# A change to a kernel

A Trainium2 kernel in raw Bass. Each change is traced through the code before it is run; then its result is given, and at the end why.

## The inputs

From the reference program:

~~~python
kernel_name = 'mk_hybrid_d1_jaxref_r4_156df9'
~~~

The reference program's inputs, by name, type and shape:

~~~text
L0_attn_a_x: float32 [2, 2048, 256]
L0_attn_a_Wq: float32 [16, 256, 16]
L0_attn_a_Wk: float32 [16, 256, 16]
L0_attn_a_Wv: float32 [16, 256, 16]
L0_attn_b_in_proj_w: float32 [8, 1024, 256]
L0_attn_b_conv_w: float32 [8, 512, 1, 4]
L0_attn_b_conv_b: float32 [8, 512]
L0_attn_b_out_proj_w: float32 [8, 256, 512]
L0_attn_b_router_w1: float32 [128, 256]
L0_attn_b_router_w2: float32 [8, 128]
L0_ffn_weight: float32 [256, 256]
~~~

## The kernel

This version passes the check below. Parts that the changes do not touch are left out, as marked.

~~~python
from contextlib import ExitStack
import numpy as np
import concourse.bass as bass
from concourse import mybir
F32 = mybir.dt.float32
F32R = mybir.dt.float32r
BF16 = mybir.dt.bfloat16
ALU = mybir.AluOpType
ACT = mybir.ActivationFunctionType
AX = mybir.AxisListType
P = 128
BATCH, SEQ, EMB = 2, 2048, 256
TOK = BATCH * SEQ
TILES = TOK // P
SBLK = TOK // 512
KC = EMB // P
HEADS, DH = 16, 16
GRP = 4
NGRP = HEADS // GRP
QBLK = SEQ // 512
KTILES = SEQ // P
EXPERTS, INNER, TAPS, RH = 8, 512, 4, 128
CCH = INNER // P
EPS = 1e-5
SCORE_SCALE = float(DH) ** -0.5
NEG = -1e30
SPLIT_Q = (0, 0, 0, 1, 1, 2)
SPLIT_K = (0, 1, 2, 0, 1, 0)
QK_ROWS = DH * len(SPLIT_Q)
MAX_ROWS = 3 * GRP
S_ROWS = QK_ROWS + MAX_ROWS
class Chain:
    def __init__(self, eng, sem, base=0):
        self.eng, self.sem, self.base, self.n = eng, sem, base, 0
    def __call__(self, ins):
        ins.then_inc(self.sem, 1)
        self.n += 1
        self.eng.wait_ge(self.sem, self.base + self.n)
def pipeline(eng, step):
    with eng.Fori(0, SBLK // 2 - 2) as h:
        for j in range(2):
            step(h * 2 + j, j, 3)
    for i in range(SBLK - 4, SBLK):
        step(i, i % 2, SBLK - 1 - i)
class NormBuffers:
    def __init__(self, env, keep):
        sem = env["sem"]
        self.stats = keep("stats", [P, 2, 4, 6])
        self.mean, self.var, self.diff, self.shift = (keep(n, [P, 2, 4]) for n in ("mean", "var", "diff", "shift"))
        self.rstd, self.root, self.sq, self.hv = (keep(n, [P, 2, 4]) for n in ("rstd", "root", "sq", "hv"))
        self.values = {"eps": EPS, "half": 0.5, "quarter": 0.25, "per_emb": 1.0 / EMB, "minus_half": -0.5,
                       "three_halves": 1.5, "zero": 0.0}
        self.const = {n: keep("n_" + n, [P, 4]) for n in self.values}
        self.xn = keep("xn", [P, 2, 4, EMB])
        self.counted = sem("norm_counted")
        self.root_chain, self.root_done = sem("norm_root_chain"), sem("norm_root_done")
        self.normed, self.transposed, self.set = sem("norm_normed"), sem("norm_transposed"), sem("norm_set")
    def constants(self, pool):
        pool.sem_inc(self.root_done, 2)
        pool.sem_inc(self.normed, 2)
        for name, value in self.values.items():
            pool.memset(self.const[name][:], value).then_inc(self.set, 1)
        pool.wait_ge(self.set, len(self.values))
class Norm:
    def __init__(self, env, name, number, on_act=False):
        sem = env["sem"]
        self.env, self.res, self.b, self.base, self.on_act = env, env["res"], env["norm"], number * SBLK, on_act
        self.high_done_s, self.low_done_s = sem(name + "_n_high"), sem(name + "_n_low")
    def place(self, sb, ps, used=None, per=1, outputs=None):
        self.used, self.per, self.outputs = used, per, outputs
        if outputs is None:
            self.xt_hi = sb("xt_hi", [P, 2, KC, 512], F32R)
            self.xt_lo = sb("xt_lo", [P, 2, KC, 512], F32R)
        self.ps_t = ps("ps_t", [P, KC, 512])
    def hi(self, i, j):
        return self.xt_hi[:, j] if self.outputs is None else self.outputs[0][:, :, bass.ds(i * 512, 512)]
    def lo(self, i, j):
        return self.xt_lo[:, j] if self.outputs is None else self.outputs[1][:, :, bass.ds(i * 512, 512)]
    def moments(self, dve, i, j):
        dve.wait_ge(self.b.root_done, i + self.base + 1)
        for t in range(4):
            ins = dve.bn_stats(self.b.stats[:, j, t], self.res[:, i * 4 + t, :])
        ins.then_inc(self.b.counted, 1)
    def root_of(self, pool, i, j):
        s = self.b
        link = Chain(pool, s.root_chain, (i + self.base) * 9)
        c, st = s.const, s.stats[:, j]
        mean, var, diff, y, sq, hv = (b[:, j] for b in (s.mean, s.var, s.diff, s.root, s.sq, s.hv))
        rstd, shift = s.rstd[:, j], s.shift[:, j]
        pool.wait_ge(s.counted, i + self.base + 1)
        pool.wait_ge(s.normed, i + self.base + 1)
        pool.tensor_tensor(mean, st[:, :, 1], st[:, :, 4], ALU.add)
        pool.tensor_tensor(diff, st[:, :, 1], st[:, :, 4], ALU.subtract)
        link(pool.tensor_tensor(var, st[:, :, 2], st[:, :, 5], ALU.add))
        pool.tensor_tensor(mean, mean, c["half"][:], ALU.mult)
        pool.tensor_tensor(diff, diff, diff, ALU.mult)
        link(pool.tensor_tensor(var, var, c["per_emb"][:], ALU.mult))
        pool.tensor_tensor(diff, diff, c["quarter"][:], ALU.mult)
        link(pool.tensor_tensor(var, var, c["eps"][:], ALU.add))
        link(pool.tensor_tensor(var, var, diff, ALU.add))
        pool.tensor_tensor(hv, var, c["minus_half"][:], ALU.mult)
        link(pool.tensor_tensor(y, var, c["minus_half"][:], ALU.pow))
        link(pool.tensor_tensor(sq, y, y, ALU.mult))
        link(pool.tensor_tensor(sq, sq, hv, ALU.mult))
        link(pool.tensor_tensor(sq, sq, c["three_halves"][:], ALU.add))
        pool.tensor_tensor(shift, c["zero"][:], mean, ALU.subtract)
        link(pool.tensor_tensor(rstd, y, sq, ALU.mult))
        pool.tensor_tensor(shift, shift, rstd, ALU.mult).then_inc(s.root_done, 1)
    def apply(self, eng, i, j, on_act=False):
        s = self.b
        eng.wait_ge(s.root_done, i + self.base + 1 + 2)
        eng.wait_ge(s.transposed, i + self.base + 1)
        for t in range(4):
            out, x, rstd = s.xn[:, j, t], self.res[:, i * 4 + t, :], s.rstd[:, j, t:t + 1]
            if on_act:
                ins = eng.activation(out, x, ACT.Identity, bias=s.shift[:, j, t:t + 1], scale=rstd)
            else:
                ins = eng.tensor_scalar(out, x, s.mean[:, j, t:t + 1], rstd, ALU.subtract, ALU.mult)
        ins.then_inc(s.normed, 1)
    def begin(self, dve, ready):
        for i in range(2):
            ready(i)
            self.moments(dve, i, i)
        if not self.on_act:
            self.apply(dve, 0, 0)
        ready(2)
        self.moments(dve, 2, 0)
        if not self.on_act:
            self.apply(dve, 1, 1)
        self.low(dve, 0, 0)
    def begin_act(self, act):
        if self.on_act:
            self.apply(act, 0, 0, True)
            self.apply(act, 1, 1, True)
        self.high(act, 0, 0)
    def turn(self, pe, i, j):
        pe.wait_ge(self.b.normed, i + self.base + 1 + 2)
        pe.wait_ge(self.low_done_s, i + 1)
        for c in range(KC):
            for t in range(4):
                ins = pe.transpose(self.ps_t[:, c, t * P:(t + 1) * P], self.b.xn[:, j, t, c * P:(c + 1) * P],
                                   self.env["ident"][:])
        ins.then_inc(self.b.transposed, 1)
    def high(self, act, i, j):
        act.wait_ge(self.b.transposed, i + self.base + 1 + 2)
        if self.used is not None:
            act.wait_ge(self.used, (i + 1) * self.per)
        act.activation(self.hi(i, j), self.ps_t[:], ACT.Copy).then_inc(self.high_done_s, 1)
    def low(self, dve, i, j):
        dve.wait_ge(self.high_done_s, i + 1)
        dve.tensor_tensor(self.lo(i, j), self.ps_t[:], self.hi(i, j).bitcast(F32), ALU.subtract)\
           .then_inc(self.low_done_s, 1)
    def wait_parts(self, pe, i):
        pe.wait_ge(self.low_done_s, i + 1 + 1)
def load_rows(eng, env, qk_parts, b, g, t):
    buf, split = ((env["q"][b], SPLIT_Q), (env["k"][b], SPLIT_K))[t]
    for r, p in enumerate(split):
        src = qk_parts[t, p, bass.ts(g, GRP * DH), b * SEQ:(b + 1) * SEQ]
        eng.dma_start(buf[DH * r:DH * (r + 1)], src.rearrange("(j d) t -> d j t", d=DH))\
           .then_inc(env["qk_loaded"][b], 16)
def load_qk(sp, env, qk_parts, b, g):
    for t in range(2):
        load_rows(sp, env, qk_parts, b, g, t)
def phase_project(nc, env, consts, x, wq_t, wk_t, wv_t, wf_t, qk_parts):
    with ExitStack() as ctx:
        def sb(name, shape, dt=F32):
            return ctx.enter_context(nc.sbuf_tensor("pj_" + name, shape, dt))
        def ps(name, shape):
            return ctx.enter_context(nc.psum_tensor("pj_" + name, shape, F32))
        def sem(name):
            return env["sem"]("pj_" + name)
        res, v_all = env["res"], env["v_all"]
        part = sb("part", [P, 2, 4, 3, 512], BF16)
        w_raw = sb("w_raw", [P, 3, KC, EMB])
        w_hi = sb("w_hi", [P, 3, KC, EMB], F32R)
        w_lo = sb("w_lo", [P, 3, KC, EMB], F32R)
        rest = sb("rest", [P, 4, 512])
        ps_p = ps("ps_p", [P, 6, 512])
        f_raw, below = sb("f_raw", [P, KC, EMB]), sb("below", [P, KC, EMB])
        absum, abcopy, half, nhalf = (sb(n, [P, 1]) for n in ("absum", "abcopy", "half", "neg_half"))
        w_tern, scale = env["w_tern"], env["scale"]
        loaded_x = [sem(f"loaded_x{n}") for n in ("0", "1", "2", "_rest")]
        loaded_w, loaded_c = sem("loaded_w"), env["const_loaded"]
        w_hi_done, w_lo_done = sem("w_hi"), sem("w_lo")
        projected, first_done, rest_done, mid_done, low_done = (
            sem("projected"), sem("first"), sem("rest"), sem("mid"), sem("low"))
        norm = Norm(env, "pj", 0)
        norm.place(sb, ps, projected, 6)
        v_done, stored = sem("v_done"), env["stored"]
        f_loaded, f_summed, f_total, f_chain = sem("f_loaded"), sem("f_summed"), sem("f_total"), sem("f_chain")
        with nc.Block() as block:
            @block.sync
            def _(sp):
                for j in range(2):
                    sp.sem_inc(stored[j], 64)
                xv = x.rearrange("b (n p) d -> p (b n) d", p=P)
                def load_x(s):
                    sp.dma_start(res[:, 4 * s:4 * s + 4, :], xv[:, 4 * s:4 * s + 4, :]).then_inc(loaded_x[min(s, 3)], 16)
                load_x(0)
                for s, w in enumerate((wq_t, wk_t, wv_t)):
                    sp.dma_start(w_raw[:, s], w.rearrange("(c p) n -> p c n", p=P)).then_inc(loaded_w, 16)
                load_x(1)
                for name, (src, _, _) in consts.items():
                    sp.dma_start(env[name][:], src).then_inc(env["const_loaded"], 16)
                for s in range(2, SBLK):
                    load_x(s)
                sp.dma_start(f_raw[:], wf_t.rearrange("(c p) n -> p c n", p=P)).then_inc(f_loaded, 16)
                def step(i, p, left):
                    for j in range(4):
                        dst = qk_parts[j // 2, :, (j % 2) * P:(j % 2 + 1) * P, bass.ds(i * 512, 512)]
                        sp.wait_ge(low_done, i * 4 + j + 1 + 4)
                        sp.dma_start(dst.rearrange("a p t -> p a t"), part[:, p, j]).then_inc(stored[p], 16)
                    if left == SBLK // 2 - 3:
                        for j in range(2):
                            sp.wait_ge(stored[j], (SBLK // 2 // 2) * 64 + 64)
                        load_rows(sp, env, qk_parts, 0, 0, 0)
                pipeline(sp, step)
            @block.scalar
            def _(act):
                act.sem_inc(v_done, 2)
                act.wait_ge(loaded_w, 48)
                act.activation(w_hi[:], w_raw[:], ACT.Copy).then_inc(w_hi_done, 1)
                norm.begin_act(act)
                def step(i, p, left):
                    if left > 0:
                        norm.high(act, i + 1, 1 - p)
                    act.wait_ge(stored[p], (i - p) * 32 + 64)
                    for j in range(4):
                        act.wait_ge(projected, i * 6 + j + 1 + 12)
                        act.activation(part[:, p, j, 0], ps_p[:, j], ACT.Copy).then_inc(first_done, 1)
                    for j in range(2):
                        act.wait_ge(projected, i * 6 + j + 5 + 12)
                        act.activation(v_all[:, bass.ds(i * 4 + 2 * j, 2), :, :].rearrange("p a h d -> p (a h d)"),
                                       ps_p[:, 4 + j], ACT.Copy).then_inc(v_done, 1)
                    for j in range(4):
                        act.wait_ge(rest_done, i * 4 + j + 1 + 4)
                        act.activation(part[:, p, j, 1], rest[:, j], ACT.Copy).then_inc(mid_done, 1)
                    if left == SBLK // 2 - 3:
                        for j in range(2):
                            act.wait_ge(stored[j], (SBLK // 2 // 2) * 64 + 64)
                        load_rows(act, env, qk_parts, 0, 0, 1)
                pipeline(act, step)
            @block.gpsimd
            def _(pool):
                pool.sem_inc(low_done, 4)
                norm.b.constants(pool)
                for i in range(3):
                    norm.root_of(pool, i, i % 2)
                def step(i, p, left):
                    if left > 2:
                        norm.root_of(pool, i + 3, 1 - p)
                    for j in range(4):
                        pool.wait_ge(mid_done, i * 4 + j + 1)
                        pool.tensor_tensor(part[:, p, j, 2], rest[:, j], part[:, p, j, 1], ALU.subtract)\
                            .then_inc(low_done, 1)
                pipeline(pool, step)
            @block.vector
            def _(dve):
                dve.sem_inc(rest_done, 4)
                def ready(i):
                    dve.wait_ge(loaded_x[i], 16)
                    if i == 2:
                        dve.wait_ge(w_hi_done, 1)
                        dve.tensor_tensor(w_lo[:], w_raw[:], w_hi[:].bitcast(F32), ALU.subtract).then_inc(w_lo_done, 1)
                norm.begin(dve, ready)
                dve.wait_ge(loaded_x[3], 16 * (SBLK - 3))
                def step(i, p, left):
                    if left > 1:
                        norm.apply(dve, i + 2, p)
                    if left > 0:
                        norm.low(dve, i + 1, 1 - p)
                    for j in range(4):
                        dve.wait_ge(first_done, i * 4 + j + 1)
                        dve.wait_ge(low_done, i * 4 + j + 1)
                        dve.tensor_tensor(rest[:, j], ps_p[:, j], part[:, p, j, 0], ALU.subtract).then_inc(rest_done, 1)
                        if j == 1 and left > 2:
                            norm.moments(dve, i + 3, 1 - p)
                pipeline(dve, step)
                link = Chain(dve, f_chain)
                dve.wait_ge(f_loaded, 16)
                link(dve.tensor_reduce(absum[:], f_raw[:], AX.XY, ALU.add, apply_absolute_value=True))
                dve.tensor_copy(abcopy[:], absum[:]).then_inc(f_summed, 1)
                dve.wait_ge(f_total, 1)
                link(dve.tensor_scalar(scale[:], norm.ps_t[:, 0, 0:1], 1.0 / (EMB * EMB), EPS, ALU.mult, ALU.max))
                link(dve.tensor_scalar(half[:], scale[:], 0.5, None, ALU.mult))
                link(dve.tensor_scalar(nhalf[:], scale[:], -0.5, None, ALU.mult))
                link(dve.tensor_scalar(below[:], f_raw[:], nhalf[:, 0:1], None, ALU.is_lt))
                dve.scalar_tensor_tensor(out=w_tern[:], in0=f_raw[:], scalar=half[:, 0:1], in1=below[:],
                                         op0=ALU.is_gt, op1=ALU.subtract)
            @block.tensor
            def _(pe):
                pe.sem_inc(norm.low_done_s, 1)
                pe.sem_inc(norm.b.transposed, 2)
                pe.sem_inc(projected, 12)
                pe.wait_ge(loaded_c, env["const_dmas"] * 16)
                norm.turn(pe, 0, 0)
                pe.wait_ge(w_lo_done, 1)
                def step(i, p, left):
                    if left > 0:
                        norm.turn(pe, i + 1, 1 - p)
                    norm.wait_parts(pe, i)
                    hi, lo = norm.xt_hi[:, p], norm.xt_lo[:, p]
                    for j in range(4):
                        pe.wait_ge(rest_done, i * 4 + j + 1)
                        n = 0
                        for c in range(KC):
                            cols = slice((j % 2) * P, (j % 2 + 1) * P)
                            for a, b in ((w_hi, hi), (w_hi, lo), (w_lo, hi)):
                                ins = pe.matmul(ps_p[:, j], a[:, j // 2, c, cols], b[:, c],
                                                start=(n == 0), stop=(n == 3 * KC - 1))
                                n += 1
                        ins.then_inc(projected, 1)
                    for j in range(2):
                        pe.wait_ge(v_done, i * 2 + j + 1)
                        for t in range(2):
                            n = 0
                            tok = slice((2 * j + t) * P, (2 * j + t + 1) * P)
                            for c in range(KC):
                                for a, b in ((hi, w_hi), (lo, w_hi), (hi, w_lo)):
                                    ins = pe.matmul(ps_p[:, 4 + j, t * EMB:(t + 1) * EMB], a[:, c, tok], b[:, 2, c],
                                                    start=(n == 0), stop=(n == 3 * KC - 1))
                                    n += 1
                        ins.then_inc(projected, 1)
                pipeline(pe, step)
                pe.wait_ge(norm.low_done_s, SBLK + 1)
                pe.wait_ge(f_summed, 1)
                pe.matmul(norm.ps_t[:, 0, 0:1], env["ones"][:], abcopy[:], start=True, stop=True).then_inc(f_total, 1)
NORM_AHEAD = {66: [("moments", 0, 0)], 68: [("moments", 0, 1)], 70: [("apply", 0, 0)], 72: [("moments", 0, 2)],
              74: [("apply", 0, 1)]}
LEAD = 32
def attention_blocks():
    return [(b, q) for b in range(BATCH) for q in range(QBLK)]
def max_stream():
    out = []
    for b, q in attention_blocks():
        block = [("max", b, q, qt, pair, ch) for qt in range(4) for pair in range(GRP // 2) for ch in range(q + 1)]
        out += [(step, step is block[-1]) for step in block]
    return out
def with_lifts(stream):
    out, pending, wait = [], None, 0
    for step, last in stream:
        out.append(step)
        if pending:
            wait += 1
            if wait == 2:
                out.append(("lift",) + pending)
            elif wait == 3:
                out.append(("place",) + pending)
                pending = None
        if last:
            out.append(("negate",) + step[1:3])
            pending, wait = step[1:3], 0
    if pending:
        out += [("lift",) + pending, ("place",) + pending]
    return out
def attention_prologue():
    return with_lifts(max_stream()[:LEAD])
def attention_order(final):
    stream = max_stream()
    stream = with_lifts(stream[LEAD:] + ([] if final else stream[:LEAD]))
    tiles = [(b, q, u) for b, q in attention_blocks() for u in range(4 * (q + 1))]
    per_batch = len(tiles) // BATCH
    last_block = per_batch - 4 * QBLK
    early = 2 * per_batch + 4 - LEAD
    order = []
    at = made = 0
    for x, (b, q, u) in enumerate(tiles):
        y = x % per_batch + 1
        if y <= last_block:
            target = early * y // last_block
        else:
            target = early + (2 * per_batch - early) * (y - last_block) // (per_batch - last_block)
        target += (x // per_batch) * 2 * per_batch
        mine = []
        while at < len(stream) and (made < target or stream[at][0] != "max"):
            mine.append(stream[at])
            made += stream[at][0] == "max"
            at += 1
        cut = 1
        before = 2 if mine else 3
        order += [("score", b, q, u, h) for h in range(before)] + mine[:cut]
        if x:
            order.append(("value",) + tiles[x - 1])
        order += [("score", b, q, u, h) for h in range(before, GRP)]
        if x and tiles[x - 1][:2] != tiles[x][:2]:
            order.append(("copy",) + tiles[x - 1][:2])
        turn = x > 1 and tiles[x - 2][:2] != tiles[x - 1][:2]
        if turn:
            order.append(("turn",) + tiles[x - 2][:2])
        order += mine[cut:]
        if turn:
            order.append(("add",) + tiles[x - 2][:2])
        if final and x in NORM_AHEAD:
            order += NORM_AHEAD[x]
    order += [("value",) + tiles[-1], ("copy",) + tiles[-1][:2], ("turn",) + tiles[-1][:2], ("add",) + tiles[-1][:2]]
    return order
def phase_attention(nc, env, qk_parts, max_rows, following):
    with ExitStack() as ctx:
        def sb(name, shape, dt=F32):
            return ctx.enter_context(nc.sbuf_tensor("at_" + name, shape, dt))
        sem = env["sem"]
        ident, identb, mask_q, mask_k = env["ident"], env["identb"], env["mask_q"], env["mask_k"]
        res, v_all = env["res"], env["v_all"]
        env["k"].append(sb("k1", [S_ROWS, GRP, SEQ], BF16))
        env["q"].append(sb("q1", [S_ROWS, GRP, SEQ], BF16))
        kb, qb = env["k"], env["q"]
        vb = [sb(f"v{b}", [P, KTILES, GRP, 32]) for b in range(BATCH)]
        probs = sb("probs", [P, 2, GRP, 512])
        o_t = sb("o_t", [P, 512])
        mx = sb("mx", [P, 2, 4, GRP, QBLK])
        nm = sb("nm", [P, 4, GRP])
        nm_r = sb("nm_r", [P, 4, GRP])
        nm3 = sb("nm3", [P, 4, 3, GRP], BF16)
        zero = sb("zero", [P, 4, GRP])
        lift_row = sb("lift_row", [P, 512], BF16)
        rden = sb("rden", [P, 4, GRP])
        gain = sb("gain", [P, 4, GRP, DH])
        S_BANKS = 3
        ps_s = ctx.enter_context(nc.psum_tensor("at_ps_s", [P, S_BANKS, 512], F32))
        ps_m = ctx.enter_context(nc.psum_tensor("at_ps_m", [P, 2, 2, 512], F32))
        ps_o = ctx.enter_context(nc.psum_tensor("at_ps_o", [P, 512], F32))
        prologue, loop_order, final_order = attention_prologue(), attention_order(False), attention_order(True)
        kinds = [o[0] for o in loop_order]
        n_score, n_value, n_block = kinds.count("score"), kinds.count("value"), BATCH * QBLK
        SLOT_KINDS = ("max", "lift", "turn")
        n_pro = sum(o[0] in SLOT_KINDS for o in prologue)
        pro_lifts = sum(o[0] == "lift" for o in prologue)
        n_slot = sum(k in SLOT_KINDS for k in kinds)
        assert n_pro % 2 == 0 and n_slot % 2 == 0 and n_score % GRP == 0 and n_value % 2 == 0
        qk_loaded = env["qk_loaded"]
        v_copied = [sem(f"at_v_copied{b}") for b in range(BATCH)]
        rows_set, v_ones = sem("at_rows_set"), sem("at_v_ones")
        scored, exped, valued = sem("at_scored"), sem("at_exped"), sem("at_valued")
        slot_made, slot_read = sem("at_slot_made"), sem("at_slot_read")
        negated, nm_ready, lift_chain, placed = sem("at_negated"), sem("at_nm_ready"), sem("at_lift_chain"), sem("at_placed")
        o_copied, added, turn_chain = sem("at_o_copied"), sem("at_added"), sem("at_turn_chain")
        QK_DMAS = 2 * len(SPLIT_Q)
        slot_b = [ps_m[:, k, 0, 0:256].bitcast(BF16) for k in range(2)]
        def tiles_through(b, q):
            blocks = attention_blocks()
            return sum(4 * (x[1] + 1) for x in blocks[:blocks.index((b, q)) + 1])
        def item_end(b, g):
            return g * n_value - (BATCH - 1 - b) * (n_value // BATCH)
        with nc.Block() as block:
            @block.sync
            def _(sp):
                for j in range(2):
                    sp.wait_ge(env["stored"][j], (SBLK // 2 + 1) * 64)
                load_qk(sp, env, qk_parts, 1, 0)
                for b in range(BATCH):
                    sp.dma_start(kb[b][QK_ROWS:S_ROWS], max_rows).then_inc(rows_set, 16)
                with sp.Fori(1, NGRP) as g:
                    for b in range(BATCH):
                        sp.wait_ge(valued, item_end(b, g))
                        load_qk(sp, env, qk_parts, b, g)
            @block.gpsimd
            def _(pool):
# ... lines 458 to 462 left out
                def copy_v(b, g, t):
                    at = bass.ds(g * (GRP * DH) + (b * KTILES + t) * HEADS * DH, GRP * DH)
                    return pool.tensor_copy(vb[b][:, t, :, 0:DH], v_flat[:, at].rearrange("p (h d) -> p h d", h=GRP))
                def cut_max(n):
                    link = Chain(pool, lift_chain, n * 3)
                    pool.wait_ge(negated, n + 1)
                    link(pool.tensor_tensor(nm3[:, :, 0], nm[:], zero[:], ALU.add))
                    link(pool.tensor_tensor(nm_r[:], nm[:], nm3[:, :, 0], ALU.subtract))
                    link(pool.tensor_tensor(nm3[:, :, 1], nm_r[:], zero[:], ALU.add))
                    pool.tensor_tensor(nm3[:, :, 2], nm_r[:], nm3[:, :, 1], ALU.subtract).then_inc(nm_ready, 1)
# ... lines 473 to 477 left out
                def turn(g, order):
                    n_lift = v = 0
                    for step in order:
# ... lines 481 to 484 left out
                        elif kind == "value":
                            t, odd = divmod(v % (n_value // BATCH), 2)
                            if t < KTILES and odd and (order is loop_order or b == 0):
                                if t == 0:
                                    pool.wait_ge(valued, g * n_value + v)
# ... lines 490 to 499 left out
            def _(pe):
                def max_step(step, slot, g, ahead):
                    _, b, q, qt, pair, ch = step
                    if (qt, pair, ch) == (0, 0, 0) and q == 0:
                        pe.wait_ge(qk_loaded[b], (g + 1 + ahead) * QK_DMAS * 16)
                    diag = ch == q
# ... lines 506 to 515 left out
                def lift(slot, n):
                    pe.wait_ge(nm_ready, n + 1)
                    for qt in range(4):
                        ins = pe.transpose(slot_b[slot][QK_ROWS:S_ROWS, qt * P:(qt + 1) * P],
                                           nm3[:, qt].rearrange("p a h -> p (a h)"), identb[:])
                    ins.then_inc(slot_made, 1)
                pe.sem_inc(exped, 2)
                k = n_lift = 0
                for step in prologue:
                    if step[0] in SLOT_KINDS and k >= 2:
                        pe.wait_ge(slot_read, k - 1)
                    if step[0] == "max":
# ... lines 528 to 533 left out
                def turn(g, order):
                    s = k = v = n_lift = n_turn = 0
                    for step in order:
# ... lines 537 to 539 left out
                        if kind == "score":
                            u, h = step[3:]
                            if u == 0 and h == 0:
                                pe.wait_ge(placed, g * n_block + b * QBLK + q + 2)
                            pe.wait_ge(exped, g * n_score + max(s, min(s + 1, 2)))
# ... lines 545 to 556 left out
                        elif kind == "value":
                            u = step[3]
                            if u == 0 and q == 0:
                                pe.wait_ge(v_copied[b], g + 1)
                                pe.wait_ge(v_ones, BATCH + 1)
                            if u == 0 and (b or q):
                                pe.wait_ge(o_copied, g * n_block + b * QBLK + q)
                            pe.wait_ge(exped, g * n_score + GRP * (v + 1) + 2)
# ... lines 565 to 586 left out
            def _(act):
                def turn(g, order):
                    s = n = k = 0
                    turn_slot = 0
                    for step in order:
                        kind, b, q = step[:3]
                        if kind == "score":
                            u, h = step[3:]
                            act.wait_ge(scored, g * n_score + s + 1)
                            unit = s // GRP
                            if unit >= 2 and h == 0:
                                act.wait_ge(valued, g * n_value + unit - 1)
                            width = 512 - max(u - 4 * q, 0) * P
# ... lines 600 to 616 left out
                def max_step(step, slot, made):
                    _, b, q, qt, pair, ch = step
                    dve.wait_ge(slot_made, made + 1)
                    width = (qt + 1) * P if ch == q else 512
                    dve.tensor_reduce(mx[:, q % 2, qt, 2 * pair:2 * pair + 2, ch], ps_m[:, slot, :, 0:width],
                                      AX.X, ALU.max).then_inc(slot_read, 1)
                def negate(q, made):
                    dve.wait_ge(slot_read, made)
                    dve.tensor_reduce(nm[:], mx[:, q % 2, :, :, 0:q + 1], AX.X, ALU.max, negate=True)\
                       .then_inc(negated, 1)
                def fetch(slot, n, made):
                    dve.wait_ge(slot_made, made + 1)
                    dve.wait_ge(placed, n + 1)
                    dve.tensor_copy(lift_row[QK_ROWS:S_ROWS, :], slot_b[slot][QK_ROWS:S_ROWS, :]).then_inc(slot_read, 1)
                def place(b, q, made):
                    dve.wait_ge(slot_read, made)
                    dve.tensor_copy(qb[b][QK_ROWS:S_ROWS, :, q * 512:(q + 1) * 512],
                                    lift_row[QK_ROWS:S_ROWS, :].unsqueeze(1).to_broadcast([MAX_ROWS, GRP, 512]))\
                       .then_inc(placed, 1)
# ... lines 636 to 689 left out
def transposed_block(res, s):
    return res[:, bass.ts(s, 4), :].rearrange("p t d -> p (t d)").rearrange("p (c q) -> p c q", c=KC)
def phase_ffn(nc, env, name, norm, following=None, out=None):
    with ExitStack() as ctx:
        def sb(n, shape, dt=F32):
            return ctx.enter_context(nc.sbuf_tensor(f"{name}_{n}", shape, dt))
        def ps(n, shape):
            return ctx.enter_context(nc.psum_tensor(f"{name}_{n}", shape, F32))
        def sem(n):
            return env["sem"](f"{name}_{n}")
# ... lines 700 to 702 left out
        made, added = sem("made"), sem("added")
        turned, joined, stored = sem("turned"), sem("joined"), sem("stored")
        untranspose = following is None
        norm.place(sb, ps, made)
        with nc.Block() as block:
            @block.sync
            def _(sp):
                if out is not None:
                    ov = out.rearrange("b (n p) d -> p (b n) d", p=P)
                    with sp.Fori(0, SBLK) as s:
                        sp.wait_ge(added, s + 1 + 1)
                        sp.dma_start(ov[:, bass.ts(s, 4), :], res[:, bass.ts(s, 4), :]).then_inc(stored, 16)
                    sp.wait_ge(stored, SBLK * 16)
            @block.scalar
            def _(act):
# ... lines 718 to 724 left out
                def step(i, p, left):
                    if left > 0:
                        norm.high(act, i + 1, 1 - p)
                    if left > 1:
                        norm.apply(act, i + 2, p, True)
                    elif following:
                        following.apply(act, i + 2 - SBLK, p, True)
                pipeline(act, step)
            @block.gpsimd
            def _(pool):
                if untranspose:
                    for i in range(3):
                        norm.root_of(pool, i, i % 2)
                def step(i, p, left):
                    if left > 2:
                        norm.root_of(pool, i + 3, 1 - p)
                    elif following:
                        following.root_of(pool, i + 3 - SBLK, 1 - p)
                pipeline(pool, step)
# ... lines 744 to 746 left out
                def ready(i):
                    dve.wait_ge(joined, i + 1)
# ... lines 749 to 753 left out
                def step(i, p, left):
                    if left > 2:
                        norm.moments(dve, i + 3, 1 - p)
                    elif following:
                        dve.wait_ge(added, i + 3 - SBLK + 1 + 1)
                        following.moments(dve, i + 3 - SBLK, 1 - p)
                    if left > 0:
                        norm.low(dve, i + 1, 1 - p)
                    dve.wait_ge(made, i + 1 + 2)
                    r = res[:, bass.ds(i * 4, 4), :]
                    dve.scalar_tensor_tensor(out=r, in0=ps_f[:], scalar=scale[:, 0:1], in1=r,
                                             op0=ALU.mult, op1=ALU.add).then_inc(added, 1)
# ... lines 766 to 794 left out
WIN, WOUT = KC * 2 * INNER, CCH * EMB
PIECES = SBLK - 2
PIECE = (WIN + WOUT) // PIECES
def load_weights(sp, env, win_t, wout_t, e):
    w_raw = env["w_raw"]
    sp.dma_start(w_raw[:, 0:WIN].rearrange("p (c n) -> p c n", c=KC),
                 win_t[bass.ds(e, 1)].rearrange("a (c p) n -> p (a c) n", p=P)).then_inc(env["w_loaded"], 16)
    sp.dma_start(w_raw[:, WIN:].rearrange("p (c n) -> p c n", c=CCH),
                 wout_t[bass.ds(e, 1)].rearrange("a (c p) n -> p (a c) n", p=P)).then_inc(env["w_loaded"], 16)
def phase_router(nc, env, norm, w1_t, w2_t, win_t, wout_t):
    with ExitStack() as ctx:
        def sb(n, shape, dt=F32):
            return ctx.enter_context(nc.sbuf_tensor("rt_" + n, shape, dt))
        def ps(n, shape):
            return ctx.enter_context(nc.psum_tensor("rt_" + n, shape, F32))
        def sem(n):
            return env["sem"]("rt_" + n)
# ... lines 812 to 839 left out
            def _(sp):
                sp.dma_start(w1_raw[:], w1_t.rearrange("(c p) n -> p c n", p=P)).then_inc(loaded, 16)
                sp.dma_start(w2[:], w2_t).then_inc(loaded, 16)
                load_weights(sp, env, win_t, wout_t, 0)
            @block.gpsimd
            def _(pool):
                pool.iota(idx[:], pattern=[[0, TILES], [1, EXPERTS]], base=0, channel_multiplier=0,
                          allow_small_or_imprecise_dtypes=True).then_inc(idx_done, 1)
                def step(i, p, left):
                    if left > 2:
                        norm.root_of(pool, i + 3, 1 - p)
                pipeline(pool, step)
                pool.wait_ge(env["w_hi_done"], PIECES)
                pool.tensor_tensor(env["w_lo"][:, 0], env["w_raw"][:], env["w_hi"][:, 0].bitcast(F32), ALU.subtract)\
                    .then_inc(env["w_lo_done"], PIECES)
# ... lines 855 to 860 left out
                def move(i, p):
                    src = res[:].rearrange("p t d -> p (t d)")[:, bass.ds(i * (4 * EMB), 4 * EMB)]
                    act.activation(res_cur[:, p].rearrange("p t d -> p (t d)"), src, ACT.Copy).then_inc(moved, 1)
# ... lines 864 to 866 left out
                def step(i, p, left):
                    if left > 0:
                        norm.high(act, i + 1, 1 - p)
                    act.wait_ge(hidden, i + 1)
                    act.wait_ge(logit, i + 1)
                    act.wait_ge(turned, i + 2)
                    act.activation(rh[:, p], ps_r[:], ACT.Silu).then_inc(silu_done, 1)
                    if left > 0:
                        move(i + 1, 1 - p)
                    act.wait_ge(turned, i + 1 + 2)
                    act.activation(transposed_block(res, i), ps_b[:], ACT.Copy).then_inc(kept, 1)
# ... lines 878 to 888 left out
                def step(i, p, left):
                    if left > 1:
                        norm.apply(dve, i + 2, p)
                    if left > 2:
                        norm.moments(dve, i + 3, 1 - p)
                    if left > 0:
                        norm.low(dve, i + 1, 1 - p)
# ... lines 896 to 898 left out
                def wide(a):
                    return a[:].unsqueeze(2).to_broadcast([P, TILES, EXPERTS])
                def pick(out, top):
                    link(dve.tensor_reduce(top[:], lg[:], AX.X, ALU.max))
                    link(dve.tensor_tensor(out[:], lg[:], wide(top), ALU.not_equal))
                    link(dve.scalar_tensor_tensor(out=out[:], in0=out[:], scalar=float(EXPERTS), in1=idx[:],
                                                  op0=ALU.mult, op1=ALU.add))
                    link(dve.tensor_reduce(m2[:], out[:], AX.X, ALU.min))
                    link(dve.tensor_tensor(out[:], out[:], wide(m2), ALU.is_equal))
# ... lines 908 to 960 left out
def phase_mixture(nc, env, win_t, conv_w, conv_b, wout_t, comb_t, keep_hist):
    with ExitStack() as ctx:
        def sb(n, shape, dt=F32):
            return ctx.enter_context(nc.sbuf_tensor("mx_" + n, shape, dt))
        def ps(n, shape):
            return ctx.enter_context(nc.psum_tensor("mx_" + n, shape, F32))
        def sem(n):
            return env["sem"]("mx_" + n)
        res, ht_hi, ht_lo = env["res"], env["ht_hi"], env["ht_lo"]
        HIST = TAPS - 1
        ACT_BUFS = 4
# ... lines 972 to 985 left out
        def w_in(buf, par, c, col):
            at = c * 2 * INNER + col
            return buf[:, par, at:at + P]
        def w_out(buf, par, ch, half):
            at = WIN + ch * EMB + half * P
            return buf[:, par, at:at + P]
# ... lines 992 to 998 left out
        CH_E = SBLK * CCH
        def walk(eng):
            yield 0, 0, 0, 0, 0, None
            with eng.Fori(0, EXPERTS // 2) as pair:
                for par in range(2):
                    e = pair * 2 + par
                    if par:
                        yield 1, e, 0, 0, e * SBLK, 0
                    yield par, e, 1, 1, e * SBLK + 1, par
                    with eng.Fori(1, SBLK // 2) as half:
                        for j in range(2):
                            yield par, e, half * 2 + j, j, e * SBLK + half * 2 + j, par
                yield 0, e + 1, 0, 0, (e + 1) * SBLK, 1
        with nc.Block() as block:
            @block.sync
            def _(sp):
# ... lines 1015 to 1023 left out
                def refill(e, last):
                    sp.wait_ge(w_lo_done, (e + 1) * PIECES)
                    load_weights(sp, env, win_t, wout_t, e if last else e + 1)
                def load_comb(e, s, j):
                    sp.wait_ge(weighted, e * SBLK + s + 1)
                    src = comb_t[bass.ds(s * 4, 4), bass.ds(e, 1), :].rearrange("a e t -> e a t")
                    sp.dma_start(comb[:, j].rearrange("p (a t) -> p a t", a=4), src.to_broadcast([P, 4, P]))\
                      .then_inc(comb_loaded[j], 16)
                def turn(pair, last):
                    for par in range(2):
                        e = pair * 2 + par
                        load_comb(e, 1, 1)
                        with sp.Fori(1, SBLK // 2) as half:
                            for j in range(2):
                                load_comb(e, half * 2 + j, j)
                        if par and last:
                            break
                        refill(e + 1, last)
                        load_comb(e + 1, 0, 0)
# ... lines 1043 to 1048 left out
            def _(pe):
                pe.sem_inc(o_made, ACT_BUFS)
                def gated_in(par, e, s, j, n, c):
                    k = n * CCH + c
                    if s is not None and c == 0:
                        pe.wait_ge(w_lo_done, (e + 1) * PIECES)
                    tok = bass.ds(s * 512, 512)
# ... lines 1056 to 1064 left out
                def project_out(par, j, n, c):
                    k = n * CCH + c
                    pe.wait_ge(lo_done, k + 1 + 2)
                    if c == 0:
                        pe.wait_ge(weighted, n + 1)
                    for half in range(KC):
                        hi, lo = (w_out(w, par, c, half) for w in (w_hi, w_lo))
                        for i, (a, b) in enumerate(((hi, act_hi), (hi, act_lo), (lo, act_hi))):
                            ins = pe.matmul(ps_o[:, j, half], a, b[:, c], start=(c == 0 and i == 0),
                                            stop=(c == CCH - 1 and i == 2))
                    ins.then_inc(o_made, 1)
                for par, e, s, j, n, prev in walk(pe):
# ... lines 1077 to 1085 left out
            def _(act):
# ... lines 1087 to 1089 left out
                def silu(n, c):
                    k = n * CCH + c
                    act.wait_ge(tap, (k + 1) * TAPS)
                    act.wait_ge(lo_done, k + 1)
                    act.activation(act_x[:, c % 2], conv[:, c % 2], ACT.Silu).then_inc(silu_done, 1)
                def cut(n, c):
                    k = n * CCH + c
                    act.wait_ge(mul_done, k + 1 + 2)
                    act.wait_ge(o_made, k + 1)
                    act.activation(act_hi[:, c], act_x[:, c % 2], ACT.Copy).then_inc(hi_done, 1)
                for par, e, s, j, n, prev in walk(act):
                    if isinstance(s, int) and s == 1:
                        act.wait_ge(w_loaded, (e + 2) * 32)
                        act.wait_ge(o_made, e * CH_E + ACT_BUFS)
                    for c in range(CCH):
# ... lines 1105 to 1113 left out
                        elif prev is not None:
                            silu(n - 1, CCH - 1)
                        if c == 1 and not isinstance(s, int):
                            at = bass.ds(s * PIECE - 2 * PIECE, PIECE)
                            act.activation(w_hi[:, 1 - par, at], w_raw[:, at], ACT.Copy).then_inc(w_hi_done, 1)
# ... lines 1119 to 1123 left out
            def _(dve):
# ... lines 1125 to 1137 left out
                    def w(i):
                        return cw[:, bass.ds(e, 1), c, i:i + 1].rearrange("p a b -> p (a b)")
# ... lines 1140 to 1147 left out
                def multiply(n, c):
                    k = n * CCH + c
                    dve.wait_ge(silu_done, k + 1 + 2)
                    dve.wait_ge(gated, k + 1 + 2)
                    dve.tensor_tensor(act_x[:, c % 2], act_x[:, c % 2], gate[:, c % 2], ALU.mult).then_inc(mul_done, 1)
                def weigh(j, n):
                    dve.wait_ge(o_made, (n + 1) * CCH + ACT_BUFS)
                    dve.wait_ge(added, n + 1)
                    dve.tensor_tensor(part[:], ps_o[:, j], comb[:, j].unsqueeze(1).to_broadcast([P, KC, 512]),
                                      ALU.mult).then_inc(weighted, 1)
                for par, e, s, j, n, prev in walk(dve):
                    for c in range(CCH):
# ... lines 1160 to 1162 left out
                        elif prev is not None:
                            multiply(n - 1, CCH - 1)
                        if c == CCH - 1 and prev is not None:
                            dve.wait_ge(comb_loaded[1 - j], (n + j) * 8)
                            weigh(1 - j, n - 1)
            @block.gpsimd
            def _(pool):
                pool.sem_inc(lo_done, 2)
                pool.sem_inc(added, 1)
                def low(n, c):
                    k = n * CCH + c
                    pool.wait_ge(hi_done, k + 1)
                    pool.tensor_tensor(act_lo[:, c], act_x[:, c % 2], act_hi[:, c].bitcast(F32), ALU.subtract)\
                        .then_inc(lo_done, 1)
                def accumulate(s, n):
                    pool.wait_ge(weighted, n + 1 + 2)
                    r = res[:, bass.ds(s * 4, 4), :].rearrange("p t d -> p (t d)")
                    pool.tensor_tensor(r, r, part[:].rearrange("p c q -> p (c q)"), ALU.add).then_inc(added, 1)
                for par, e, s, j, n, prev in walk(pool):
                    for c in range(CCH):
                        if c > 1:
                            low(n, c - 2)
                        elif prev is not None:
                            low(n - 1, c + 2)
                        if c == 2 and not isinstance(s, int):
                            at = bass.ds(s * PIECE - 2 * PIECE, PIECE)
                            pool.wait_ge(w_hi_done, (e + 1) * PIECES + s - 1)
                            pool.tensor_tensor(w_lo[:, 1 - par, at], w_raw[:, at], w_hi[:, 1 - par, at].bitcast(F32),
                                               ALU.subtract).then_inc(w_lo_done, 1)
                    if prev is not None:
                        if isinstance(s, int) and s == 0:
                            accumulate(SBLK - 1, n - 1)
                        else:
                            accumulate(s - 1, n - 1)
def transformer(nc, x, wq_t, wk_t, wv_t, win_t, conv_w, conv_b, wout_t, w1_t, w2_t, wf_t,
                identity, identity_b, mask_q, mask_k, max_rows, ones, keep_hist, out):
    qk_parts = nc.dram_tensor("qk_parts", [2, 3, EMB, TOK], BF16, kind="Internal").ap()
    comb_t = nc.dram_tensor("comb_t", [TILES, EXPERTS, P], F32, kind="Internal").ap()
    with ExitStack() as ctx:
        def keep(name, shape, dt=F32):
            return ctx.enter_context(nc.sbuf_tensor("sb_" + name, shape, dt))
        env = {"sem": lambda name: ctx.enter_context(nc.semaphore(name))}
# ... lines 1205 to 1214 left out
        with ExitStack() as attention:
            env["v_all"] = attention.enter_context(nc.sbuf_tensor("v_all", [P, TILES, HEADS, DH], F32))
            for name in ("k", "q"):
                env[name] = [attention.enter_context(nc.sbuf_tensor(f"at_{name}0", [S_ROWS, GRP, SEQ], BF16))]
            env["qk_loaded"] = [env["sem"](f"qk_loaded{b}") for b in range(BATCH)]
            env["stored"] = [env["sem"](f"qk_stored{j}") for j in range(2)]
            phase_project(nc, env, consts, x, wq_t, wk_t, wv_t, wf_t, qk_parts)
            phase_attention(nc, env, qk_parts, max_rows, norm_f1)
        phase_ffn(nc, env, "f1", norm_f1, norm_rt)
        with ExitStack() as mixture:
            def for_mixture(name, shape, dt=F32):
                return mixture.enter_context(nc.sbuf_tensor(name, shape, dt))
# ... lines 1227 to 1235 left out
def kernel(L0_attn_a_x, L0_attn_a_Wq, L0_attn_a_Wk, L0_attn_a_Wv, L0_attn_b_in_proj_w, L0_attn_b_conv_w,
# ... lines 1237 to 1240 left out
    def heads_out(w):
        return np.ascontiguousarray(np.asarray(w).transpose(1, 0, 2).reshape(EMB, HEADS * DH))
    def t(w):
        return np.ascontiguousarray(np.swapaxes(np.asarray(w), -1, -2))
    def channels(w, *inner):
        return np.ascontiguousarray(np.moveaxis(np.asarray(w).reshape(EXPERTS, CCH, P, *inner), 2, 0))
# ... lines 1247 to 1264 left out
    args = {n: nc.dram_tensor(n, a.shape, mybir.dt.from_np(a.dtype), kind="ExternalInput").ap() for n, a in arrays.items()}
    out = nc.dram_tensor("out", (BATCH, SEQ, EMB), F32, kind="ExternalOutput").ap()
# ... lines 1267 to 1269 left out
~~~

## The check

Each version is built for the chip and then run in the instruction-level simulator with its race detector on. The run must end, and the outputs must be finite and agree with the reference within bounds. A version can fail by a data race, a semaphore race, a deadlock, NaN or inf, wrong values, a read of memory that it has not written, or a refusal by the build. The simulator fills memory that was never written with NaN and refuses most reads of bytes that still belong to an earlier tile.

## Change 1, to the kernel above

~~~diff
--- before.py
+++ after.py
@@ -210,9 +210,9 @@
                         dst = qk_parts[j // 2, :, (j % 2) * P:(j % 2 + 1) * P, bass.ds(i * 512, 512)]
                         sp.wait_ge(low_done, i * 4 + j + 1 + 4)
                         sp.dma_start(dst.rearrange("a p t -> p a t"), part[:, p, j]).then_inc(stored[p], 16)
-                    if left == SBLK // 2 - 3:
+                    if isinstance(i, int) and left == SBLK // 2 - 1:
                         for j in range(2):
-                            sp.wait_ge(stored[j], (SBLK // 2 // 2) * 64 + 64)
+                            sp.wait_ge(stored[j], (SBLK // 2) * 32 + 64)
                         load_rows(sp, env, qk_parts, 0, 0, 0)
                 pipeline(sp, step)
             @block.scalar
@@ -235,9 +235,9 @@
                     for j in range(4):
                         act.wait_ge(rest_done, i * 4 + j + 1 + 4)
                         act.activation(part[:, p, j, 1], rest[:, j], ACT.Copy).then_inc(mid_done, 1)
-                    if left == SBLK // 2 - 3:
+                    if isinstance(i, int) and left == SBLK // 2 - 1:
                         for j in range(2):
-                            act.wait_ge(stored[j], (SBLK // 2 // 2) * 64 + 64)
+                            act.wait_ge(stored[j], (SBLK // 2) * 32 + 64)
                         load_rows(act, env, qk_parts, 0, 0, 1)
                 pipeline(act, step)
             @block.gpsimd
~~~

### Trace

1. Hunk 1 (sync queue, `step` of `phase_project`): the guard moves from `left == SBLK // 2 - 3` to `isinstance(i, int) and left == SBLK // 2 - 1`, and the threshold is rewritten as `(SBLK // 2) * 32 + 64`. It touches `stored[0..1]`, DRAM `qk_parts[0]`, `env["q"][0]` and `qk_loaded[0]`. Hunk 2 (scalar queue): the same guard and threshold, touching `stored[0..1]`, `qk_parts[1]`, `env["k"][0]` and `qk_loaded[0]`. No allocation or shape changes.

2. Constants: TOK = 4096, so SBLK = 8 and SBLK // 2 = 4. `pipeline` runs `Fori(0, 2)` with j in 0..1, so i = 0..3 are symbolic with left = 3; then i = 4, 5, 6, 7 are Python ints with left = 3, 2, 1, 0. The old guard (left == 1) fired at i = 6. The new one (left == 3) matches the symbolic trips too, but `h * 2 + j` is a loop expression, and `isinstance(i, int)` rejects it. It fires once, at i = 4, with p = 0.
Threshold old: 2 * 64 + 64 = 192. New: 4 * 32 + 64 = 192. The number is unchanged; only the moment moves.

3. What must be finished? `load_rows(..., 0, 0, t)` reads `qk_parts[t, p, bass.ts(0, 64), 0:2048]`, tokens of blocks i = 0..3. Block i writes columns `bass.ds(i * 512, 512)` and raises `stored[i % 2]` by 4 * 16 = 64. Both semaphores start at 64 through `sp.sem_inc(stored[j], 64)`. So 192 on `stored[0]` should mean blocks 0 and 2, and 192 on `stored[1]` blocks 1 and 3.

4. Can block 4's stores fill `stored[0]` early on the sync queue? They are issued just before the new wait and use the same semaphore, and the Trainium skill on DMA warns that two DMAs in flight sharing one semaphore can satisfy a wait before the earlier one landed. Follow the chain: before writing `part[:, 0]` for i = 4, ScalarE runs `act.wait_ge(stored[p], (i - p) * 32 + 64)` = 192. No block 4 store exists then, so 192 is exactly 64 + blocks 0 and 2 complete. Sync issues block 4, j = 0 only after `low_done` reaches 4 * 4 + 0 + 1 + 4 = 21, the 17th real increment, which follows `mid_done`, hence ScalarE's i = 4 work. The count is therefore already a genuine 192 before any block 4 increment exists.

5. And `stored[1]`? Block 5 is issued by sync only in the next trip, after this wait in its program order. At i = 4 the only contributors are blocks 1 and 3: 64 + 64 + 64 = 192, so every increment is required. For ScalarE's wait, block 5 needs `part` written by ScalarE at i = 5, later in its own stream. No foreign increment can stand in.

6. ScalarE's wait on `stored[0]` at i = 4: the same 192 was awaited at the top of the same trip, so block 4 stores that have meanwhile raised it to 256 change nothing.

7. Does either new wait hang? On ScalarE the wait needs block 3's stores. They need `low_done` for i = 3, which needs `mid_done` from ScalarE's i = 3, already issued. GpSimd's and VectorE's i = 3 work hangs on nothing from ScalarE past i = 4's `mid_done`. Sync's wait covers only DMAs it already issued. Both waits end; the cost is a pause.

8. DRAM overlap: blocks 4 to 7 may write while the loads run. Block 4 starts at column 2048 and block 7 ends at 4096; the load reads columns 0:2048 of each row. Rows interleave but no element is shared.

9. Destinations: rows 0..95 of `env["q"][0]` and `env["k"][0]`. They are allocated in the `attention` stack before `phase_project` opens its own tensors and remain open across it, so `part`, `w_raw` and the rest have other bytes. No printed line of `phase_project` between i = 4 and i = 6 accesses them. Rows 96 and up are written by `max_rows` in the next phase.

10. Counts downstream: each queue still issues 6 loads, 6 * 16 * 2 = 192 on `qk_loaded[0]`, equal to `QK_DMAS * 16` = 12 * 16. The later `stored` wait of 5 * 64 = 320 is 64 + four blocks per parity, untouched. Lines left out of `transformer` and PE's `max_step` do not decide the new timing.

11. Forecast: the riskiest access is the sync load of `qk_parts` behind a `stored[0]` count that block 4 also feeds; `act.wait_ge(stored[p], (i - p) * 32 + 64)` at i = 4, reached through `low_done` 21, closes it. With the other places closed as well, the version should pass.

Verdict before the run: it passes the check (chance of passing: 95 in 100).

### Result

The version passed the check. It also gave the right result on a Trainium2 chip.

## Why change 1 passed

A near version deadlocked:

~~~text
DeadlockException: Deadlock detected!
simulate(): machine quiescent with 22 timeline(s) still parked — deadlock:
  Core 0: SP waits for an instruction of its own.
  The program has branches, so an instruction said to be still to come may never run.
  Core 0: SP is stuck at I-113 (EventSemaphore, just before kernel.py:159): qk_stored0 (Sem115) is 128 and must be >= 192. SP I-87 (DMACopy, 
~~~

From that version to this one:

~~~diff
--- before.py
+++ after.py
@@ -211,5 +211,5 @@
                         sp.wait_ge(low_done, i * 4 + j + 1 + 4)
                         sp.dma_start(dst.rearrange("a p t -> p a t"), part[:, p, j]).then_inc(stored[p], 16)
-                    if left == SBLK // 2 - 1:
+                    if isinstance(i, int) and left == SBLK // 2 - 1:
                         for j in range(2):
                             sp.wait_ge(stored[j], (SBLK // 2) * 32 + 64)
@@ -236,5 +236,5 @@
                         act.wait_ge(rest_done, i * 4 + j + 1 + 4)
                         act.activation(part[:, p, j, 1], rest[:, j], ACT.Copy).then_inc(mid_done, 1)
-                    if left == SBLK // 2 - 1:
+                    if isinstance(i, int) and left == SBLK // 2 - 1:
                         for j in range(2):
                             act.wait_ge(stored[j], (SBLK // 2) * 32 + 64)
~~~

The easiest place to break was the guard. `step` runs inside `eng.Fori(0, SBLK // 2 - 2)` with `left` fixed at 3 and `i` the loop expression `h * 2 + j`, and again with Python integers 4 to 7. The new value `left == SBLK // 2 - 1` is also 3, so alone it emits the block in all the loop's trips. `isinstance(i, int)` confines it to i = 4.

The near version lacks that test. On the first trip sync has issued block 0 only: `stored[0]` goes from 64 to 128, while the wait asks for 192. Blocks 2 and later come from sync itself, after that wait. The message says just this: `qk_stored0` "is 128 and must be >= 192", and "SP waits for an instruction of its own".

At i = 4 the blocks 0 to 3 are issued, so both semaphores reach 64 + 2 * 64 = 192. Block 4 cannot supply the count on `stored[0]`: ScalarE's `act.wait_ge(stored[p], (i - p) * 32 + 64)` already demands 192 before `part` is filled. The loads read columns 0:2048, which are blocks 0 to 3. The rule comes from the code; the message confirms it.

The trace in hindsight. The forecast was right. Step 2 decided it: it counted left = 3 in the symbolic trips and named `isinstance(i, int)` as what rejects them; the near version's message confirms that danger. Steps 4 and 5 closed the early-count doubt, and recounting gives 192 on both semaphores and `low_done` 21. Step 9 is false in one sentence, "Rows 96 and up are written by `max_rows`": that holds for `kb` only, while `qb`'s rows are written by VectorE in `place`, from `lift_row`. Both are in the next phase, so the conclusion stands. The pass settles the doubts of steps 7 and 8 in the simulator; the chip run gave the right result too.

To carry over. When a guard on a step shared by a hardware loop and an unrolled tail changes, list every trip whose constants match it, and check that each wait it emits can be met by work issued before it.
